# Chunk-parallel tanh RNN followed by a top-2-of-8 gated expert layer

A Trainium2 kernel in Tile, and a series of changes to it. Each change is traced through the code, then its result is given.

The first loop advances the 64 chunks of each of the two sequences together from `S0` to step 63: TensorE adds the recurrent products onto seeded PSUM tiles `acc`, and ScalarE writes the tanh states, the last 16 steps of which go to `hall`. Routing work is queued with `at` and issued by `run` in order of its step number; it computes top-2 weights, sends token rows to DRAM and builds slot indices by one-hot matmuls. The expert loop then walks `units`, gathering 128-token tiles, splitting tokens and weights into high and low parts for the matmuls, and scatter-adding the scaled results into `out`. Overflow tiles are handled by extra units and a runtime loop, and a check of the chunks' start states selects the sequential `stepwise` path when they have not converged. Tile supplies the semaphores and slots, while `pe` and the `InOrder` wrappers pin program order on the engines.

## The inputs

The reference program's inputs, by name, type and shape:

~~~text
x: float32 [2, 1024, 256]
cond_1024: float32 [2, 256]
L0_cond_Wx: float32 [256, 256]
L0_cond_Wh: float32 [256, 256]
L0_cond_b: float32 [256]
L0_ffn_gate_w: float32 [8, 256]
L0_ffn_wg: float32 [8, 1024, 256]
L0_ffn_wu: float32 [8, 1024, 256]
L0_ffn_wd: float32 [8, 256, 1024]
~~~

## The kernel

This version passes the check below.

~~~python
from contextlib import ExitStack
import concourse.bass as bass
import concourse.tile as tile
from concourse import mybir
from concourse.bass import ds
from concourse._compat import with_exitstack
F32 = mybir.dt.float32
F32R = mybir.dt.float32r
F16 = mybir.dt.float16
I32 = mybir.dt.int32
U32 = mybir.dt.uint32
AF = mybir.ActivationFunctionType
ALU = mybir.AluOpType
AX = mybir.AxisListType
PSUM = bass.MemoryType.PSUM
DRAM = bass.MemoryType.DRAM
P = 128
D = 256
NT = 2048
L = 16
R = 16
E = 8
FF = 1024
NIC = FF // P
SPE = NT // P
MT = 4
KO = 3
ROW = D + E
S0 = 8
S16 = 28
GRP = 4
NA = 8
ET = 2
PIECES = (4, 6, 8, 10, 12, 14)
TOL = 2.0**-18
class InOrder:
    def __init__(self, tc, engine):
        self.tc, self.engine = tc, engine
    def __getattr__(self, name):
        f = getattr(self.engine, name)
        return lambda *a, **k: self.tc.keep_in_program_order(f(*a, **k))
@with_exitstack
def rnn_moe(ctx, tc, xT, xrows, h0T, Wx, Wh, b, gw, W, out):
    nc = tc.nc
    pe = tc.keep_in_program_order
    vec, act, pool = (InOrder(tc, e) for e in (nc.vector, nc.scalar, nc.gpsimd))
    cst = ctx.enter_context(tc.tile_pool(name="cst", bufs=1))
    dram = ctx.enter_context(tc.tile_pool(name="dram", bufs=1, space=DRAM))
    ov = ctx.enter_context(tc.tile_pool(name="ov", bufs=1))
    wctx = ctx.enter_context(ExitStack())
    rows_d = dram.tile([NT, ROW], F32, name="rows_d")
    rows_e = dram.tile([NA * P, ROW], F32, name="rows_e")
    ig = cst.tile([P, 2, P + E], F32, name="ig")
    ident = cst.tile([P, P], F32, name="ident")
    iota_i = cst.tile([P, P], I32, name="iota_i")
    iota_f = cst.tile([P, P], F32, name="iota_f")
    part_i = cst.tile([P, R], I32, name="part_i")
    tokp1 = cst.tile([P, R], F32, name="tokp1")
    iota_m = cst.tile([P, P, 2 * GRP], F16, name="iota_m")
    tok16 = cst.tile([P, R, 2], F16, name="tok16")
    trash = cst.tile([P, E * SPE // MT, MT], F32, name="trash").rearrange("p a b -> p (a b)")
    trash_i = cst.tile([P, E * SPE // MT, MT], I32, name="trash_i")
    upper = cst.tile([P, P], F16, name="upper")
    ones16 = cst.tile([P, P], F16, name="ones16")
    base = cst.tile([P, E], F16, name="base")
    last = cst.tile([P, E, SPE - MT], F32, name="last")
    nc.gpsimd.iota(iota_i, pattern=[[1, P]], base=0, channel_multiplier=0)
    nc.gpsimd.iota(part_i, pattern=[[P, R]], base=1, channel_multiplier=1)
    nc.gpsimd.iota(trash_i, pattern=[[0, E * SPE // MT], [P, MT]], base=NT + 1, channel_multiplier=1)
    def constants(part):
        if part == 0:
            vec.tensor_copy(iota_f, iota_i)
            vec.tensor_copy(tokp1, part_i)
            vec.tensor_scalar(ident, iota_f, 1.0, tokp1[:, 0:1], ALU.add, ALU.is_equal)
        elif part == 1:
            vec.tensor_scalar(upper, iota_f, 1.0, tokp1[:, 0:1], ALU.add, ALU.is_gt)
            vec.tensor_copy(ig[:, 0, 0:P], ident)
            vec.tensor_copy(ig[:, 1, E : P + E], ident)
            vec.tensor_copy(iota_m, iota_f.unsqueeze(2).to_broadcast([P, P, 2 * GRP]))
        elif part == 2:
            vec.tensor_copy(tok16, tokp1.unsqueeze(2).to_broadcast([P, R, 2]))
            vec.tensor_copy(trash, trash_i.rearrange("p a b -> p (a b)"))
            vec.memset(ones16, 1.0)
            vec.tensor_scalar(base, iota_f[:, 0:E], float(SPE), None, ALU.mult)
        else:
            v = last.rearrange("p e t -> p (e t)")
            vec.tensor_scalar(v, iota_f[:, 0 : E * (SPE - MT)], float(P), float(MT * P), ALU.mult, ALU.add)
            vec.scalar_tensor_tensor(last, iota_f[:, 0:E].unsqueeze(2).to_broadcast([P, E, SPE - MT]), float(MT * P), last, ALU.mult, ALU.add)
    wpool = wctx.enter_context(tc.tile_pool(name="wpool", bufs=2))
    rawp = wctx.enter_context(tc.tile_pool(name="rawp", bufs=3))
    hidp = wctx.enter_context(tc.tile_pool(name="hidp", bufs=4))
    gp = wctx.enter_context(tc.tile_pool(name="gp", bufs=13))
    rt = wctx.enter_context(tc.tile_pool(name="rt", bufs=2))
    pgu = wctx.enter_context(tc.tile_pool(name="pgu", bufs=4, space=PSUM))
    ptp = wctx.enter_context(tc.tile_pool(name="ptp", bufs=2, space=PSUM))
    py = wctx.enter_context(tc.tile_pool(name="py", bufs=1, space=PSUM))
    def pgu_tile():
        return pgu.tile([P, 512], F32, name="pgu_t", tag="pgu")
    def ptr_tile():
        return ptp.tile([P, 512], F32, name="ptr", tag="ptr")
    def y_tile(i):
        return py.tile([P, 512], F32, name=f"yb{i}")
    def raw_tile():
        return rawp.tile([P, 2048], F32, name="raw", tag="raw")
    def split_tiles():
        t = {}
        for nm in ("gu_g", "gu_u"):
            t[nm] = [wpool.tile([P, 2, FF], F32R, name=f"{nm}{i}", tag=f"{nm}{i}") for i in range(2)]
        t["d"] = [wpool.tile([P, NIC, D], F32R, name=f"wd{i}", tag=f"wd{i}") for i in range(2)]
        return t
    def flat(t):
        return t.rearrange("p a c -> p (a c)")
    NAMES = ("gu_g", "gu_u", "d")
    def split_piece(t, raws, n, eng):
        c, o = n // 2, n % 2 * 1024
        hi, lo = (flat(v)[:, o : o + 1024] for v in t[NAMES[c]])
        raw = raws[c][:, o : o + 1024]
        pe(nc.scalar.copy(hi, raw))
        pe(eng.tensor_tensor(lo, raw, hi.bitcast(F32), ALU.subtract))
    inv = cst.tile([P, P], F32, name="inv")
    gidx = cst.tile([P, P], I32, name="gidx")
    sidx = cst.tile([P, P], I32, name="sidx")
    flags = cst.tile([P, 4], F32, name="flags")
    flags_i = cst.tile([P, 4], I32, name="flags_i")
    inv_e = cst.tile([P, ET], F32, name="inv_e")
    def gather_index(gi, v):
        vec.tensor_scalar(gi, v, -1.0, 0.0, ALU.add, ALU.max)
    def scatter_index(si, v, e_):
        vec.scalar_tensor_tensor(e_, v, 0.0, trash[:, 0 : v.shape[1]], ALU.is_equal, ALU.mult)
        vec.scalar_tensor_tensor(si, v, -1.0, e_, ALU.add, ALU.add)
    early = split_tiles()
    hall = [flat(t).bitcast(F32).rearrange("p (r c) -> p r c", r=R) for t in early["gu_g"]]
    xs = [flat(t).bitcast(F32) for t in early["gu_u"]]
    spare = [flat(t) for t in early["d"]]
    w_first = split_tiles()
    c1 = wctx.enter_context(ExitStack())
    rp = c1.enter_context(tc.tile_pool(name="rp", bufs=1))
    hp = c1.enter_context(tc.tile_pool(name="hp", bufs=3))
    rows2 = ov.tile([P, GRP * ROW], F32, name="rows2")
    wx = rp.tile([P, 2, D], F32, name="wx")
    wh = rp.tile([P, 2, D], F32, name="wh")
    bs = rp.tile([P, 2], F32, name="bs")
    h0 = rp.tile([P, 2, 2], F32, name="h0")
    zl = cst.tile([P, P], F32, name="zl")
    warm = rt.tile([P, 1], F32, name="warm")
    vec.memset(zl, 0.0)
    def load_x(eng, a, c):
        for k in range(2):
            eng.dma_start(xs[k][:, a:c], xT[k * P : (k + 1) * P, a:c])
    nc.sync.dma_start(wx, Wx.rearrange("(k p) h -> p k h", p=P))
    load_x(act, 1024, 1280)
    nc.sync.dma_start(bs, b.rearrange("(j p) -> p j", p=P))
    act.activation(warm, zl[:, 0:1], AF.Tanh)
    for c in range(4):
        constants(c)
    load_x(nc.sync, 1280, 1536)
    nc.sync.dma_start(h0, h0T.rearrange("(k p) b -> p k b", p=P))
    nc.sync.dma_start(wh, Wh.rearrange("(k p) h -> p k h", p=P))
    for a, c in ((1536, 2048), (0, 512), (512, 1024)):
        load_x(nc.sync, a, c)
    gwv = gw.rearrange("(k p) e -> p k e", p=P)
    nc.sync.dma_start(ig[:, 0, P : P + E], gwv[:, 0, :])
    nc.sync.dma_start(ig[:, 1, 0:E], gwv[:, 1, :])
    def start_output():
        nc.sync.dma_start(out[0:NT, :], xrows)
        nc.sync.dma_start(out[NT : NT + MT * P, :], xrows[0 : MT * P, :])
    wh16 = rp.tile([P, 2, D], F16, name="wh16")
    wxs = [rp.tile([P, 2, D], F32R, name=f"wx{i}") for i in range(2)]
    xparts = [
        [spare[0][:, o + i * 512 : o + (i + 1) * 512].rearrange("p (k t) -> p k t", k=2) for i in range(2)]
        for o in (0, 1024)
    ]
    xw = [
        hidp.tile([P, 512], F32R, name=nm, tag=nm).bitcast(F32).rearrange("p (j i t) -> p j i t", j=2, i=2)
        for nm in ("hh", "hl")
        for _ in range(4)
    ]
    acc = [[pgu_tile()[:, 0:P] for j in range(2)] for a in range(2)]
    pos_ps = y_tile(0)[:, 0 : (GRP + 1) * E].rearrange("p (i e) -> p i e", e=E)
    inv_ps = y_tile(1)[:, 0:P]
    def fl(t):
        return t.rearrange("p b q -> p (b q)")
    def bq(t):
        return t.rearrange("p (b q) -> p b q", b=2)
    for _ in range(2):
        for a in range(2):
            for j in range(2):
                pe(nc.tensor.matmul(acc[a][j], lhsT=zl, rhs=zl, start=True, stop=True, skip_group_check=True))
    order = [(S0 // 2 + m) % (R // 2) for m in range(R // 2)]
    def x_first(i):
        r = S0 + i
        pt = ptr_tile()[:, 0 : 2 * P].rearrange("p (j t) -> p j t", j=2)
        for j in range(2):
            for k in range(2):
                pe(nc.tensor.matmul(pt[:, j, :], lhsT=wx[:, k, j * P : (j + 1) * P], rhs=xs[k][:, r * P : (r + 1) * P], start=(k == 0), stop=(k == 1)))
        vec.tensor_tensor(xw[r // 2][:, :, i, :], pt, bs.unsqueeze(2).to_broadcast([P, 2, P]), ALU.add)
    def x_split(n, k, eng, low=pool):
        m = order[n]
        hi, lo = (t[:, k, :] for t in xparts[n % 2])
        x = xs[k][:, m * 2 * P : (m + 1) * 2 * P]
        (act.copy if eng is act else eng.tensor_copy)(hi, x)
        low.tensor_tensor(lo, x, hi.bitcast(F32), ALU.subtract)
    def x_product(n, j):
        m = order[n]
        pt = ptr_tile()[:, 0 : 2 * P]
        ops = [(wxs[a][:, k, j * P : (j + 1) * P], xparts[n % 2][c][:, k, :]) for k in range(2) for a, c in ((0, 0), (1, 0), (0, 1))]
        for i, (l, r) in enumerate(ops):
            pe(nc.tensor.matmul(pt, lhsT=l, rhs=r, start=(i == 0), stop=(i == len(ops) - 1)))
        return pt
    def x_store(n, j, pt):
        vec.tensor_scalar(xw[order[n]][:, j].rearrange("p i t -> p (i t)"), pt, bs[:, j : j + 1], None, ALU.add)
    def seed(s, fresh=None):
        sh = 3 - s // L
        r = s % L
        for j in range(2):
            to = bq(acc[s % 2][j])[:, :, sh:64]
            if j == 1 and fresh is not None:
                vec.tensor_scalar(to, bq(fresh[:, r % 2 * P : (r % 2 + 1) * P])[:, :, 0 : 64 - sh], bs[:, j : j + 1], None, ALU.add)
            else:
                copy = act.copy if j == 1 and s >= 50 else vec.tensor_copy
                copy(to, bq(xw[r // 2][:, j, r % 2, :])[:, :, 0 : 64 - sh])
    early_tiles, late_tiles = [], []
    NV = SPE - MT
    valid = ov.tile([P, E, NV], F32, name="valid")
    eq = ov.tile([P, P - ET], F32, name="eq")
    sel = ov.tile([P, R, E], F16, name="sel")
    hot_space = spare[1].bitcast(F16)
    groups = []
    for g in range(R // GRP):
        o = (g % 2) * 4 * GRP * P
        gr = {"r0": g * GRP, "n": GRP}
        space = rows2 if g == 2 else xs[g % 3 % 2][:, 0 : GRP * ROW]
        gr["rows"] = space.rearrange("p (i c) -> p i c", c=ROW)
        gr["am"], gr["bv"] = (hot_space[:, o + c * 2 * GRP * P : o + (c + 1) * 2 * GRP * P].rearrange("p (m i) -> p m i", m=P) for c in range(2))
        groups.append(gr)
    def route_tile(gr, r):
        i = r - gr["r0"]
        if i == 0:
            gr["mx"] = rt.tile([P, gr["n"], 8], F32, name="mx")
            gr["mi"] = rt.tile([P, gr["n"], 8], U32, name="mi")
        pt = ptr_tile()[:, 0:ROW]
        for k in range(2):
            pe(nc.tensor.matmul(pt[:, k * P : (k + 1) * P + E], lhsT=hall[k][:, r, :], rhs=ig[:, k, :], start=(k == 0), stop=(k == 1), skip_group_check=True))
        act.copy(gr["rows"][:, i, :], pt)
    def route_max(gr, r):
        i = r - gr["r0"]
        lg = gr["rows"][:, i, P : P + E]
        vec.max(gr["mx"][:, i, :], lg)
        vec.max_index(gr["mi"][:, i, :], gr["mx"][:, i, :], lg)
    def route_choice(gr):
        n = gr["n"]
        gr["oh"] = oh = rt.tile([P, n, 2, E], F32, name="oh")
        vec.tensor_tensor(
            oh,
            iota_f[:, 0:E].unsqueeze(1).unsqueeze(1).to_broadcast([P, n, 2, E]),
            gr["mi"][:, :, 0:2].unsqueeze(3).to_broadcast([P, n, 2, E]),
            ALU.is_equal,
        )
        vec.tensor_tensor(sel[:, gr["r0"] : gr["r0"] + n, :], oh[:, :, 0, :], oh[:, :, 1, :], ALU.add)
        gr["dl"] = dl = rt.tile([P, n], F32, name="dl")
        vec.tensor_tensor(dl, gr["mx"][:, :, 1], gr["mx"][:, :, 0], ALU.subtract)
    def rows_out(gr, cs):
        a, b = gr["r0"] * P, (gr["r0"] + gr["n"]) * P
        to = rows_e if b <= NA * P else rows_d
        for o, e in cs:
            nc.sync.dma_start(to[a:b, o:e].rearrange("(i p) c -> p i c", p=P), gr["rows"][:, :, o:e])
    def early_rows(g):
        a, b = g * GRP * P, (g + 1) * GRP * P
        act.dma_start(rows_d[a:b, :], rows_e[a:b, :])
    def route_exp(gr):
        gr["ex"] = rt.tile([P, gr["n"]], F32, name="ex")
        act.activation(gr["ex"], gr["dl"], AF.Exp)
    def route_position(gr):
        n, r0 = gr["n"], gr["r0"]
        w = n + 1
        ops = [(ones16, base.unsqueeze(1).to_broadcast([P, w, E]), pos_ps), (upper, sel[:, r0 : r0 + n, :], pos_ps[:, 0:n, :])]
        for r in range(r0 + n):
            m = max(0, r - r0 + 1)
            ops.append((ones16, sel[:, r : r + 1, :].to_broadcast([P, w - m, E]), pos_ps[:, m:w, :]))
        for m, (l, x, o) in enumerate(ops):
            pe(nc.tensor.matmul(
                o.rearrange("p i e -> p (i e)"), lhsT=l, rhs=x,
                start=(m == 0), stop=(m == len(ops) - 1), skip_group_check=True))
    def route_code(gr):
        n = gr["n"]
        rows = route_rows(gr)
        tmp = rt.tile([P, n, 2, E], F32, name="tmp")
        next(rows)
        vec.tensor_tensor(tmp, gr["oh"], pos_ps[:, 0:n, :].unsqueeze(2).to_broadcast([P, n, 2, E]), ALU.mult)
        code = rt.tile([P, n, 2], F32, name="code")
        next(rows)
        vec.tensor_reduce(code, tmp, AX.X, ALU.add)
        next(rows)
        big = 1.5 * 2.0**23 * P
        vv = rt.tile([P, n, 2], F32, name="vv")
        vec.tensor_scalar(vv, code, 0.5 - P / 2, big, ALU.add, ALU.add)
        gr["v16"] = v16 = rt.tile([P, n, 2], F16, name="v16")
        vec.tensor_scalar(v16, vv, -big, 1.0 / P, ALU.add, ALU.mult)
        gr["m16"] = m16 = rt.tile([P, n, 2], F16, name="m16")
        vec.scalar_tensor_tensor(m16, v16, -float(P), code, ALU.mult, ALU.add)
        if gr["r0"] + n == NA:
            vec.tensor_scalar(gap, pos_ps[:, n, 0:1], -1.0 / P, float(ET), ALU.mult, ALU.add)
            vec.tensor_scalar(base[:, 0:1], gap, 0.0, None, ALU.max)
    gap = ov.tile([P, 1], F32, name="gap")
    def route_onehot(gr, part):
        n, r0 = gr["n"], gr["r0"]
        sh = [P, P, 2 * n]
        def row(t):
            return t.rearrange("p i c -> p (i c)").unsqueeze(1).to_broadcast(sh)
        if part == 0:
            vec.tensor_tensor(gr["bv"], iota_m[:, :, 0 : 2 * n], row(gr["v16"]), ALU.is_equal)
        elif part == 1:
            eng = pool if gr["slow"] else vec
            eng.tensor_tensor(gr["bv"], gr["bv"], row(tok16[:, r0 : r0 + n, :]), ALU.mult)
        else:
            vec.tensor_tensor(gr["am"], iota_m[:, :, 0 : 2 * n], row(gr["m16"]), ALU.is_equal)
    def route_slots(gr, i):
        for c in range(2):
            first = gr["r0"] + i == 0 and c == 0
            last = gr["r0"] + i == R - 1 and c == 1
            pe(nc.tensor.matmul(inv_ps, lhsT=gr["am"][:, :, 2 * i + c], rhs=gr["bv"][:, :, 2 * i + c], start=first, stop=last, skip_group_check=True))
    def route_rows(gr):
        n, ex = gr["n"], gr["ex"]
        sm = rt.tile([P, n], F32, name="sm")
        vec.tensor_scalar(sm, ex, 1.0, None, ALU.add)
        yield
        pr = rt.tile([P, n, 2], F32, name="pr")
        vec.reciprocal(pr[:, :, 0], sm)
        yield
        vec.tensor_tensor(pr[:, :, 1], ex, pr[:, :, 0], ALU.mult)
        ohp = rt.tile([P, n, 2, E], F32, name="ohp")
        pool.tensor_tensor(ohp, gr["oh"], pr.unsqueeze(3).to_broadcast([P, n, 2, E]), ALU.mult)
        pool.tensor_tensor(gr["rows"][:, :, P : P + E], ohp[:, :, 0, :], ohp[:, :, 1, :], ALU.add)
        yield
    def gather(idx, rows=rows_d):
        xg = gp.tile([P, ROW], F32, name="xg")
        nc.gpsimd.indirect_dma_start(
            out=xg, out_offset=None, in_=rows[:, :],
            in_offset=bass.IndirectOffsetOnAxis(ap=idx, axis=0),
        )
        return xg
    def scatter(idx, y):
        return nc.gpsimd.indirect_dma_start(
            out=out[:, :], out_offset=bass.IndirectOffsetOnAxis(ap=idx, axis=0),
            in_=y, in_offset=None, compute_op=ALU.add,
        )
    def early_slots():
        vec.tensor_copy(inv_e, inv_ps[:, 0:ET])
        gather_index(gidx[:, 0:ET], inv_e)
        eq_e = rt.tile([P, ET], F32, name="eq_e")
        scatter_index(sidx[:, 0:ET], inv_e, eq_e)
        early_tiles.extend(gather(gidx[:, i : i + 1], rows_e) for i in range(ET))
    def all_slots():
        gather_index(gidx[:, ET:P], inv_ps[:, ET:P])
        vec.tensor_copy(inv, inv_ps)
        late_tiles.extend(gather(gidx[:, i : i + 1]) for i in range(ET, MT))
        vec.tensor_tensor(valid, pos_ps[:, GRP, :].unsqueeze(2).to_broadcast([P, E, NV]), last, ALU.is_gt)
        scatter_index(sidx[:, ET:P], inv[:, ET:P], eq)
    first_raws = [{}, {}]
    def first_load(e, c):
        first_raws[e][c] = raw_tile()
        nc.sync.dma_start(first_raws[e][c], W[e][:, c * 2048 : (c + 1) * 2048])
    def first_weights(c, o):
        hi, lo = (flat(v) for v in w_first[NAMES[c]])
        raw = first_raws[0][c]
        cc = slice(o, o + 512)
        if c == 0:
            pool.tensor_copy(hi[:, cc], raw[:, cc])
        else:
            act.copy(hi[:, cc], raw[:, cc])
        (pool if c == 0 else vec).tensor_tensor(lo[:, cc], raw[:, cc], hi[:, cc].bitcast(F32), ALU.subtract)
    todo = {}
    def at(step, f, *args):
        todo.setdefault(step, []).append(lambda: f(*args))
    def run(step):
        for t in sorted(t for t in todo if t <= step):
            for f in todo.pop(t):
                f()
    for c in range(3):
        at(16 + c, first_load, 0, c)
        at(36 + 4 * c, first_load, 1, c)
        for o in range(4):
            at((22, 29, 37)[c] + 2 * o, first_weights, c, 512 * o)
    at(28, start_output)
    for g, gr in enumerate(groups):
        gr["slow"] = g != 1
        t0 = 48 + gr["r0"] + gr["n"]
        for r in range(gr["r0"], gr["r0"] + gr["n"]):
            at(r + 49, route_tile, gr, r)
            at(min(r + 50, 64), route_max, gr, r)
        if g == R // GRP - 1:
            at(64, route_choice, gr)
            at(64.1, route_exp, gr)
            at(64.1, act.activation, warm, zl[:, 0:1], AF.Silu)
            at(64, rows_out, gr, ((0, P), (P + E, ROW)))
            at(64.12, route_position, gr)
            at(64.12, route_code, gr)
            at(64.12, rows_out, gr, ((P, P + E),))
            at(64.15, route_onehot, gr, 0)
            at(64.15, route_onehot, gr, 1)
            at(64.3, route_onehot, gr, 2)
            for i in range(gr["n"]):
                at(66.6, route_slots, gr, i)
            continue
        at(t0 + 1, route_choice, gr)
        at(t0 + 1.5, route_exp, gr)
        at(t0 + 2, route_position, gr)
        at(t0 + 2, route_code, gr)
        at(t0 + 1.5, rows_out, gr, ((0, P), (P + E, ROW)))
        at(t0 + 2, rows_out, gr, ((P, P + E),))
        at(t0 + 3, route_onehot, gr, 0)
        at(t0 + 3, route_onehot, gr, 1)
        at((t0 + 4, t0 + 3, t0 + 4.15)[g], route_onehot, gr, 2)
        for i in range(gr["n"]):
            at(t0 + (5.5, 4.5, 5.15)[g], route_slots, gr, i)
    at(60.5, early_slots)
    at(66.6, early_rows, 0)
    at(66.6, early_rows, 1)
    at(66.6, all_slots)
    inj = {}
    for s, q in ((15, 2), (31, 1), (47, 0)):
        t = rp.tile([P, 2, 2, 64], F16 if s + 1 < S16 else F32, name=f"inj{s}")
        inj[s] = (t, q)
        if q:
            nc.gpsimd.memset(t[:, :, :, 0:q], 0.0)
        for k in range(2):
            nc.gpsimd.tensor_copy(t[:, k, :, q], h0[:, k, :])
    vec.tensor_copy(flat(wxs[0]), flat(wx))
    vec.tensor_tensor(flat(wxs[1]), flat(wx), flat(wxs[0]).bitcast(F32), ALU.subtract)
    for k in range(2):
        x_split(1, k, act, (vec, pool)[k])
    x_first(0)
    vec.tensor_copy(wh16, wh)
    x_first(1)
    seed(S0 + 1)
    x_store(1, 0, x_product(1, 0))
    prev = None
    for s in range(S0, 64):
        if s > S0:
            blocks = [(0, 0), (1, 0), (0, 1), (1, 1)] if s % 2 == 0 else [(0, 0), (0, 1), (1, 0), (1, 1)]
            w = wh16 if s < S16 else wh
            for i, (j, k) in enumerate(blocks):
                if i == 2:
                    run(s - 0.5)
                pe(nc.tensor.matmul(acc[s % 2][j], lhsT=w[:, k, j * P : (j + 1) * P], rhs=prev[k], start=False, stop=True, skip_group_check=True))
        n, late = (s - S0 + 3) // 2, None
        if n < R // 2:
            pt = x_product(n, (s - S0 + 3) % 2)
            if s % 2 == 0:
                late = n, 1, pt
            else:
                x_store(n, 0, pt)
        elif s < S16:
            pt = ptr_tile()[:, 0:P]
            for _ in range(2):
                pe(nc.tensor.matmul(pt, lhsT=zl, rhs=zl, start=True, stop=True))
        q0 = 0
        if s in inj:
            t, q = inj[s]
            q0 = q + 1
            dst = [t[:, k] for k in range(2)]
        elif s >= 48:
            dst = [bq(hall[k][:, s - 48, :]) for k in range(2)]
        else:
            half = s + 1 < S16
            t = hp.tile([P, 2, 2, 64], F16 if half else F32, name="h16" if half else "h32")
            dst = [t[:, k] for k in range(2)]
        if s == S0:
            q0 = 3 - s // L
            pool.memset(t[:, :, :, 0:q0], 0.0)
        for j in range(2):
            x = bq(xw[s // 2][:, j, s % 2, :])[:, :, 0 : 64 - q0] if s == S0 else bq(acc[s % 2][j])[:, :, q0:64]
            act.activation(dst[j][:, :, q0:64], x, AF.Tanh)
        prev = [fl(d) for d in dst]
        if s + 2 < 64:
            seed(s + 2, late and late[2])
        if late:
            x_store(*late)
        if s == S0:
            for k in range(2):
                x_split(2, k, act)
        n = (s - S0 + 6) // 2
        if n < R // 2:
            x_split(n, (s - S0) % 2, act)
        run(s)
    df = ov.tile([P, 2, 2, 63], F32, name="df")
    for k in range(2):
        vec.tensor_tensor(df[:, k], inj[47][0][:, k, :, 1:64], bq(hall[k][:, L - 1, :])[:, :, 0:63], ALU.subtract)
    c1.close()
    rank = ov.tile([P, E, NV], F32, name="rank")
    one = ov.tile([P, E, NV], F32, name="one")
    okm = ov.tile([P, 1], F32, name="okm")
    okh = ov.tile([P, 1], F16, name="okh")
    def starts_flag(ps):
        pe(nc.tensor.matmul(ps, lhsT=ones16, rhs=okh, start=True, stop=True))
        vec.tensor_scalar(flags[:, 0:1], ps, P - 0.5, None, ALU.is_lt)
    def starts_check():
        vec.tensor_tensor(df, df, df, ALU.mult)
        vec.tensor_scalar(df, df, TOL * TOL, None, ALU.is_le)
        vec.tensor_reduce(okm, df, AX.XYZ, ALU.min)
        vec.tensor_copy(okh, okm)
    def rank_tables():
        vec.memset(one, 1.0)
        vec.tensor_tensor_scan(flat(rank), flat(one), flat(valid), 0.0, ALU.mult, ALU.add)
        for c in range(2):
            vec.tensor_scalar(flags[:, 1 + c : 2 + c], rank[:, E - 1, NV - 1 : NV], -float(KO + c), 0.0, ALU.add, ALU.max)
        vec.tensor_tensor(flags[:, 3:4], flags[:, 0:1], flags[:, 1:2], ALU.add)
        vec.tensor_copy(flags_i, flags)
    def extra_tables(pool, kth, n):
        sh = [P, n, E, NV]
        bc = lambda t: t.unsqueeze(1).to_broadcast(sh)
        hit = pool.tile(sh, F32, name="hit")
        scr = pool.tile(sh, F32, name="scr")
        oinv = pool.tile([P, n], F32, name="oinv")
        oe = pool.tile([P, n], F32, name="oe")
        oeq = pool.tile([P, n], F32, name="oeq")
        oe_i = pool.tile([P, n], I32, name="oe_i")
        gi = pool.tile([P, n], I32, name="ogidx")
        si = pool.tile([P, n], I32, name="osidx")
        oh = pool.tile([P, n, E], F32, name="ooh")
        vec.tensor_tensor(hit, bc(rank), kth.unsqueeze(2).unsqueeze(2).to_broadcast(sh), ALU.is_equal)
        vec.tensor_tensor(hit, hit, bc(valid), ALU.mult)
        yield
        vec.tensor_tensor(scr, hit, bc(inv.rearrange("p (e j) -> p e j", e=E)[:, :, MT:SPE]), ALU.mult)
        vec.tensor_reduce(oinv, scr, AX.XY, ALU.add)
        yield
        vec.tensor_tensor(scr, hit, iota_f[:, 0:E].unsqueeze(1).unsqueeze(3).to_broadcast(sh), ALU.mult)
        vec.tensor_reduce(oe, scr, AX.XY, ALU.add)
        vec.tensor_copy(oe_i, oe)
        yield
        gather_index(gi, oinv)
        scatter_index(si, oinv, oeq)
        vec.tensor_tensor(oh, iota_f[:, 0:E].unsqueeze(1).to_broadcast([P, n, E]), oe.unsqueeze(2).to_broadcast([P, n, E]), ALU.is_equal)
        yield gi, si, oe_i, oh
    with ExitStack() as c2:
        yp = c2.enter_context(tc.tile_pool(name="yp", bufs=4))
        exp_ = c2.enter_context(tc.tile_pool(name="extra", bufs=2))
        xp = c2.enter_context(tc.tile_pool(name="xp", bufs=2))
        def token_parts(n):
            return [xp.tile([P, 2, n * P], F32R, name=f"{nm}{n}") for nm in ("xhi", "xlo")]
        def transpose_tokens(x, tiles, which, ks):
            pt = ptr_tile()[:, 0 : len(ks) * len(which) * P].rearrange("p (k i c) -> p k i c", k=len(ks), i=len(which))
            for m, k in enumerate(ks):
                for j, i in enumerate(which):
                    pe(nc.tensor.transpose(pt[:, m, j, :], tiles[i][:, k * (P + E) : k * (P + E) + P], ident))
            c = slice(which[0] * P, (which[-1] + 1) * P)
            kk = slice(ks[0], ks[-1] + 1)
            pf = pt.rearrange("p k i c -> p k (i c)")
            hi, lo = (t[:, kk, c] for t in x)
            ordered = tiles is early_tiles
            (act if ordered else nc.scalar).copy(hi, pf)
            (vec if ordered else nc.vector).tensor_tensor(lo, pf, hi.bitcast(F32), ALU.subtract)
        def products(lhs_rhs, pt=None, terms=((0, 0), (1, 0), (0, 1)), first=True):
            if pt is None:
                pt = pgu_tile()
            for i, j in terms:
                for n, (a, b) in enumerate(lhs_rhs):
                    pe(nc.tensor.matmul(
                        pt, lhsT=a[i], rhs=b[j],
                        start=(first and i + j + n == 0), stop=(j == 1 and n == len(lhs_rhs) - 1), skip_group_check=True))
            return pt
        def gated(pg, pu):
            g = hidp.tile([P, 512], F32, name="g", bufs=2)[:, 0 : pg.shape[1]]
            nc.scalar.activation(g, pg, AF.Silu)
            nc.vector.tensor_tensor(g, g, pu, ALU.mult)
            return g
        def halves(src):
            n = src.shape[1]
            hh = hidp.tile([P, 512], F32R, name="hh")
            hl = hidp.tile([P, 512], F32R, name="hl") if n == 512 else hh[:, n : 2 * n]
            hh = hh[:, 0:n]
            nc.scalar.copy(hh, src)
            nc.vector.tensor_tensor(hl, src, hh.bitcast(F32), ALU.subtract)
            return hh, hl
        def pick(ts, k, c):
            return [t[:, k, c] for t in ts]
        class Unit:
            def __init__(u, e=None, t0=0, nt=MT, tiles=None, tab=None, k=0):
                u.main = e is not None
                u.tiles = [] if tiles is None else tiles
                u.e, u.tab, u.k = e, tab, k
                u.t0, u.nt = (t0, nt) if u.main else (0, 1)
                u.steps = NIC if u.main else 2
                u.hid, u.w, u.x, u.added = {}, None, None, []
                u.banks = lambda: [y_tile(i) for i in range(2 if u.nt == MT else 1)]
            def gather(u):
                if u.main:
                    sl = [slice(u.e * SPE + i, u.e * SPE + i + 1) for i in range(u.t0, u.t0 + u.nt)]
                    u.idx = [sidx[:, c] for c in sl]
                    if not u.tiles:
                        u.tiles.extend(gather(gidx[:, c]) for c in sl)
                    u.comb = [t[:, P + u.e : P + u.e + 1] for t in u.tiles]
                    return
                gi, si = u.tab[:2]
                u.idx = [si[:, u.k : u.k + 1]]
                u.tiles = [gather(gi[:, u.k : u.k + 1])]
            def load(u, c):
                if c == 0:
                    u.raws = {}
                    if u.main:
                        u.src = W[u.e]
                    else:
                        e = nc.values_load(u.tab[2][0:1, u.k : u.k + 1], engines=[mybir.EngineType.SP], min_val=0, max_val=E - 1)
                        u.src = W[ds(e, 1)].rearrange("a p c -> p (a c)")
                u.raws[c] = raw_tile()
                nc.sync.dma_start(u.raws[c], u.src[:, c * 2048 : (c + 1) * 2048])
            def piece(u, n, eng, after=None):
                if n == 0:
                    u.w = split_tiles()
                split_piece(u.w, u.raws, n, eng)
                if after is not None and n % 2 == 1:
                    after.load(n // 2)
            def turn(u):
                if u.x is None:
                    u.x = token_parts(u.nt)
                if u.nt < MT:
                    for i in range(u.nt):
                        transpose_tokens(u.x, u.tiles, [i], [0, 1])
                else:
                    for k in range(2):
                        transpose_tokens(u.x, u.tiles, range(u.nt), [k])
                if not u.main:
                    t = exp_.tile([P, E], F32, name="cmt")
                    pe(nc.vector.tensor_tensor(t, u.tiles[0][:, P : P + E], u.tab[3][:, u.k, :], ALU.mult))
                    cm = exp_.tile([P, 1], F32, name="cm")
                    pe(nc.vector.tensor_reduce(cm, t, AX.X, ALU.add))
                    u.comb = [cm]
            def front(u, s, between=None):
                w, x = u.w, u.x
                if u.main:
                    c = slice(s * P, (s + 1) * P)
                    n = u.nt * P
                    pt = [None, None]
                    if n == 256:
                        t = pgu_tile()
                        pt = [t[:, 0:n], t[:, n : 2 * n]]
                    pairs = [[(pick(w[nm], k, c), pick(x, k, slice(0, n))) for k in range(2)] for nm in NAMES[:2]]
                    if between is None:
                        pg, pu = (products(ab, p) for ab, p in zip(pairs, pt))
                    else:
                        pg, pu = (products(ab, p, ((0, 0), (1, 0)), ab is pairs[0]) for ab, p in zip(pairs, pt))
                        between()
                        for ab, p in zip(pairs, (pg, pu)):
                            products(ab, p, ((0, 1),))
                else:
                    c = slice(s * 512, (s + 1) * 512)
                    a = slice(0, P)
                    pg, pu = (products([(pick(x, k, a), pick(w[nm], k, c)) for k in range(2)]) for nm in NAMES[:2])
                u.hid[s] = pg, pu
            def gate(u, s):
                u.hid[s] = gated(*u.hid[s])
                if u.main:
                    u.hid[s] = halves(u.hid[s])
            def middle(u, s):
                if not u.main:
                    pt = ptr_tile()
                    for i in range(4):
                        c = slice(i * P, (i + 1) * P)
                        pe(nc.tensor.transpose(pt[:, c], u.hid[s][:, c], ident))
                    u.hid[s] = halves(pt)
            def back(u, s, which=range(4)):
                if s == 0:
                    ys = [t.rearrange("p (m d) -> p m d", d=D) for t in u.banks()]
                    per = -(-u.nt // len(ys))
                    u.y = [(ys[i // per][:, i % per, :], i % per == 0) for i in range(u.nt)]
                h = u.hid[s]
                wd = u.w["d"]
                for i in range(u.nt if u.main else 4):
                    if i not in which:
                        continue
                    ic, m = (s, i) if u.main else (4 * s + i, 0)
                    yt, first = u.y[m]
                    for n, (a, b) in enumerate(((0, 0), (0, 1), (1, 0))):
                        pe(nc.tensor.matmul(
                            yt, lhsT=h[a][:, i * P : (i + 1) * P], rhs=wd[b][:, ic, :],
                            start=(ic == 0 and first and n == 0), stop=(ic == NIC - 1 and n == 2), skip_group_check=True))
                if s == u.steps - 1:
                    for i in range(u.nt):
                        if i not in which:
                            continue
                        y = yp.tile([P, D], F32, name="y")
                        nc.scalar.activation(y, u.y[i][0], AF.Copy, scale=u.comb[i])
                        ins = scatter(u.idx[i], y).ins
                        for o in u.added:
                            tc.declare_no_dep(ins, o, reason="a unit's tiles add to different rows")
                        u.added.append(ins)
        tables = extra_tables(ov, iota_f[:, 1 : KO + 2], KO + 1)
        units = [Unit(e=0, nt=ET, tiles=early_tiles), Unit(e=0, t0=ET, nt=MT - ET, tiles=late_tiles)]
        units[0].gather()
        units[0].banks = lambda: [pgu_tile()]
        units[0].w = units[1].w = w_first
        x4 = token_parts(MT)
        for i in range(2):
            units[i].x = [t[:, :, i * ET * P : (i + 1) * ET * P] for t in x4]
        for e in range(1, E):
            units.append(Unit(e=e))
            if E - 1 - KO <= e < E - 1:
                units.append(Unit(k=e - (E - 1 - KO)))
        units[2].raws = first_raws[1]
        units[-1].banks = lambda: [y_tile(0), ptr_tile(), y_tile(1), ptr_tile()]
        steps = [(i, s) for i, u in enumerate(units) for s in range(u.steps)]
        spare = Unit(k=KO)
        units.append(spare)
        done = []
        ahead = 2
        def piece(i, n, eng):
            units[i].piece(n, eng, units[i + 1] if i + 1 < len(units) else None)
        run(64)
        for n in range(len(steps)):
            i, s = steps[n]
            u = units[i]
            if n == 0:
                u.turn()
                run(64.1)
            u.front(s, (lambda: run(64.12)) if n == 0 else None)
            run(64 + n + 0.15)
            u.gate(s)
            done.append((u, s))
            run(64 + n + 0.3)
            if n == 16:
                starts_check()
            elif n == 20:
                starts_flag(ptr_tile()[:, 0:1])
                rank_tables()
            elif 22 <= n < 26:
                tab = next(tables)
                for v in units:
                    v.tab = tab
            if n in PIECES:
                piece(2, PIECES.index(n), nc.vector)
            if s < 2 and i > 2:
                piece(i, 4 + s, nc.vector if u.main else nc.gpsimd)
            if i + 1 < len(units):
                if u.main and s == 2 and i > 0:
                    while ahead < len(units) and ahead <= i + 2 and (ahead == i + 1 or not units[i + 1].main):
                        units[ahead].gather()
                        ahead += 1
                if u.main and 2 <= s < 6 and i > 1:
                    piece(i + 1, s - 2, nc.vector)
                if not u.main:
                    piece(i + 1, 2 * s, nc.vector)
                    piece(i + 1, 2 * s + 1, nc.vector)
                if units[i + 1] is not spare and ((u.main and s == 6) or (not u.main and s == 0)):
                    if i == 0:
                        units[1].gather()
                    units[i + 1].turn()
            if 1 <= n <= len(steps):
                u, s = done[n - 1]
                u.middle(s)
            if 2 <= n < len(steps) - 2:
                u, s = done[n - 2]
                u.back(s)
            run(64 + n + 0.6)
        s = NIC - 4
        for i, which in ((s, range(4)), (s + 1, (0,)), (s + 2, (0,)), (s + 1, (1,)), (s + 3, (0,)), (s + 2, (1,)), (s + 3, (1,))):
            u.back(i, which)
        for t in (2, 3):
            for i in range(s + 1, NIC):
                u.back(i, (t,))
        spare.piece(4, nc.vector)
        spare.piece(5, nc.vector)
        def alone(u):
            u.turn()
            for s in range(2):
                u.front(s)
                u.gate(s)
            for s in range(2):
                u.middle(s)
                u.back(s)
        kc = ov.tile([P, 1], F32, name="kc")
        nc.vector.memset(kc, float(KO + 1))
        more = nc.values_load(flags_i[0:1, 1:2], min_val=0, max_val=E * NV)
        with tc.If(more > 0):
            alone(spare)
            rest = nc.values_load(flags_i[0:1, 2:3], min_val=0, max_val=E * NV)
            with tc.For_i(0, rest, 1):
                nc.vector.tensor_scalar(kc, kc, 1.0, None, ALU.add)
                *_, tab = extra_tables(exp_, kc, 1)
                u = Unit(tab=tab)
                u.gather()
                for c in range(3):
                    u.load(c)
                for n in range(6):
                    u.piece(n, nc.vector)
                alone(u)
    wctx.close()
    redo = nc.values_load(flags_i[0:1, 0:1], min_val=0, max_val=1)
    with tc.If(redo > 0):
        stepwise(tc, xT, xrows, h0T, Wx, Wh, b, W, out, ig, iota_f)
@with_exitstack
def stepwise(ctx, tc, xT, xrows, h0T, Wx, Wh, b, W, out, ig, iota_f):
    nc = tc.nc
    fp = ctx.enter_context(tc.tile_pool(name="fp", bufs=1))
    fw = ctx.enter_context(tc.tile_pool(name="fw", bufs=2))
    pa = ctx.enter_context(tc.tile_pool(name="pa", bufs=2, space=PSUM))
    xs = fp.tile([P, 2, NT], F32, name="fxs")
    wx = fp.tile([P, 2, D], F32, name="fwx")
    wh = fp.tile([P, 2, D], F32, name="fwh")
    bs = fp.tile([P, 2], F32, name="fbs")
    xw = fp.tile([P, 2, R, 2, 64], F32, name="fxw")
    hall = fp.tile([P, 2, R, 2, 64], F32, name="fhall")
    hs = fp.tile([P, 2, R, 2], F32, name="fhs")
    yacc = fp.tile([P, R, D], F32, name="fyacc")
    nc.sync.dma_start(xs, xT.rearrange("(k p) t -> p k t", p=P))
    nc.sync.dma_start(wx, Wx.rearrange("(k p) h -> p k h", p=P))
    nc.sync.dma_start(wh, Wh.rearrange("(k p) h -> p k h", p=P))
    nc.sync.dma_start(bs, b.rearrange("(j p) -> p j", p=P))
    nc.sync.dma_start(hs[:, :, R - 1, :], h0T.rearrange("(k p) b -> p k b", p=P))
    nc.sync.dma_start(yacc, xrows.rearrange("(r p) d -> p r d", p=P))
    for j in range(2):
        for g in range(4):
            pt = pa.tile([P, 512], F32, name="fpt")
            for k in range(2):
                nc.tensor.matmul(pt, lhsT=wx[:, k, j * P : (j + 1) * P], rhs=xs[:, k, g * 512 : (g + 1) * 512], start=(k == 0), stop=(k == 1))
            nc.vector.tensor_scalar(xw[:, j, 4 * g : 4 * g + 4].rearrange("p r b q -> p (r b q)"), pt, bs[:, j : j + 1], None, ALU.add)
    with tc.For_i(0, 64, 1) as q:
        xq = fw.tile([P, 2, R, 2], F32, name="fxq")
        nc.vector.tensor_copy(xq, xw[:, :, :, :, ds(q, 1)].rearrange("p j r b o -> p j r (b o)"))
        for r in range(R):
            pt = pa.tile([P, 2, 2], F32, name="fph")
            for j in range(2):
                for k in range(2):
                    nc.tensor.matmul(pt[:, j, :], lhsT=wh[:, k, j * P : (j + 1) * P], rhs=hs[:, k, (r - 1) % R, :], start=(k == 0), stop=(k == 1))
            pre = fw.tile([P, 2, 2], F32, name="fpre")
            nc.vector.tensor_tensor(pre, pt, xq[:, :, r, :], ALU.add)
            nc.scalar.activation(hs[:, :, r, :], pre, AF.Tanh)
        nc.vector.tensor_copy(hall[:, :, :, :, ds(q, 1)].rearrange("p j r b o -> p j r (b o)"), hs)
    hv = hall.rearrange("p k r b q -> p k (r b q)")
    comb = fp.tile([P, R, E], F32, name="fcomb")
    for r in range(R):
        lg = fw.tile([P, E], F32, name="flg")
        pt = pa.tile([P, E], F32, name="fpl")
        for k in range(2):
            nc.tensor.matmul(pt, lhsT=hv[:, k, r * P : (r + 1) * P], rhs=ig[:, k, (1 - k) * P : (1 - k) * P + E], start=(k == 0), stop=(k == 1))
        nc.vector.tensor_copy(lg, pt)
        mx = fw.tile([P, 8], F32, name="fmx")
        mi = fw.tile([P, 8], U32, name="fmi")
        mif = fw.tile([P, 2], F32, name="fmif")
        nc.vector.max(mx, lg)
        nc.vector.max_index(mi, mx, lg)
        nc.vector.tensor_copy(mif, mi[:, 0:2])
        pr = fw.tile([P, 4], F32, name="fpr")
        nc.vector.tensor_tensor(pr[:, 2:3], mx[:, 1:2], mx[:, 0:1], ALU.subtract)
        nc.scalar.activation(pr[:, 3:4], pr[:, 2:3], AF.Exp)
        nc.vector.tensor_scalar(pr[:, 2:3], pr[:, 3:4], 1.0, None, ALU.add)
        nc.vector.reciprocal(pr[:, 0:1], pr[:, 2:3])
        nc.vector.tensor_tensor(pr[:, 1:2], pr[:, 3:4], pr[:, 0:1], ALU.mult)
        oh = fw.tile([P, 2, E], F32, name="foh")
        for c in range(2):
            nc.vector.tensor_scalar(oh[:, c, :], iota_f[:, 0:E], mif[:, c : c + 1], pr[:, c : c + 1], ALU.is_equal, ALU.mult)
        nc.vector.tensor_tensor(comb[:, r, :], oh[:, 0, :], oh[:, 1, :], ALU.add)
    ec = fp.tile([P, 1], F32, name="fec")
    nc.vector.memset(ec, -1.0)
    with tc.For_i(0, E, 1) as e:
        w = fp.tile([P, 3 * NT], F32, name="fw_e")
        nc.sync.dma_start(w, W[ds(e, 1)].rearrange("a p c -> p (a c)"))
        nc.vector.tensor_scalar(ec, ec, 1.0, None, ALU.add)
        ohe = fw.tile([P, E], F32, name="fohe")
        nc.vector.tensor_scalar(ohe, iota_f[:, 0:E], ec, None, ALU.is_equal)
        cw = fw.tile([P, R, E], F32, name="fcw")
        nc.vector.tensor_tensor(cw, comb, ohe.unsqueeze(1).to_broadcast([P, R, E]), ALU.mult)
        ce = fw.tile([P, R], F32, name="fce")
        nc.vector.tensor_reduce(ce, cw, AX.X, ALU.add)
        for g in range(4):
            hid = fw.tile([P, NIC, 512], F32, name="fhid")
            for ic in range(NIC):
                gu = []
                for m in range(2):
                    pt = pa.tile([P, 512], F32, name="fpt")
                    for k in range(2):
                        o = m * 2 * FF + k * FF + ic * P
                        nc.tensor.matmul(pt, lhsT=w[:, o : o + P], rhs=hv[:, k, g * 512 : (g + 1) * 512], start=(k == 0), stop=(k == 1))
                    gu.append(pt)
                nc.scalar.activation(hid[:, ic, :], gu[0], AF.Silu)
                nc.vector.tensor_tensor(hid[:, ic, :], hid[:, ic, :], gu[1], ALU.mult)
            for i in range(4):
                r = 4 * g + i
                pt = pa.tile([P, D], F32, name="fpy")
                for ic in range(NIC):
                    o = 4 * FF + ic * D
                    nc.tensor.matmul(pt, lhsT=hid[:, ic, i * P : (i + 1) * P], rhs=w[:, o : o + D], start=(ic == 0), stop=(ic == NIC - 1))
                nc.vector.scalar_tensor_tensor(yacc[:, r, :], pt, ce[:, r : r + 1], yacc[:, r, :], ALU.mult, ALU.add)
    nc.sync.dma_start(out[0:NT, :].rearrange("(r p) d -> p r d", p=P), yacc)
_INS = ["xT", "xrows", "h0T", "Wx", "Wh", "b", "gw", "W"]
def kernel(x, cond_1024, L0_cond_Wx, L0_cond_Wh, L0_cond_b, L0_ffn_gate_w, L0_ffn_wg, L0_ffn_wu, L0_ffn_wd):
    import numpy as _np
    import concourse.bacc as _bacc
    import concourse.tile as _tile
    from concourse import mybir as _mybir
    from concourse.bass_utils import run_bass_kernel_spmd as _run
    x = _np.asarray(x)
    xr = x.reshape(2, 64, L, D)
    up = lambda w: _np.asarray(w).reshape(E, FF, 2, P).transpose(0, 3, 2, 1).reshape(E, P, 2 * FF)
    dn = _np.asarray(L0_ffn_wd).reshape(E, D, NIC, P).transpose(0, 3, 2, 1).reshape(E, P, NIC * D)
    ins = {
        "xT": xr.transpose(3, 2, 0, 1).reshape(D, NT),
        "xrows": xr.transpose(2, 0, 1, 3).reshape(NT, D),
        "h0T": _np.asarray(cond_1024).T,
        "Wx": L0_cond_Wx,
        "Wh": L0_cond_Wh,
        "b": L0_cond_b,
        "gw": _np.asarray(L0_ffn_gate_w).T,
        "W": _np.concatenate([up(L0_ffn_wg), up(L0_ffn_wu), dn], axis=2),
    }
    nc = _bacc.Bacc("TRN2", target_bir_lowering=False, num_devices=1)
    arrays, args = {}, []
    for name in _INS:
        a = _np.ascontiguousarray(ins[name])
        arrays[f"in_{name}_dram"] = a
        args.append(nc.dram_tensor(f"in_{name}_dram", a.shape, _mybir.dt.from_np(a.dtype), kind="ExternalInput").ap())
    out = nc.dram_tensor("out_0_dram", (NT + MT * P, D), _mybir.dt.float32, kind="ExternalOutput").ap()
    with _tile.TileContext(nc) as tc:
        rnn_moe(tc, *args, out)
    r = _run(nc, [arrays], core_ids=[0])
    got = r.results[0]["out_0_dram"][:NT]
    return _np.ascontiguousarray(got.reshape(L, 2, 64, D).transpose(1, 2, 0, 3).reshape(2, 1024, D))
~~~

## The check

Each version is built for the chip and then run in the instruction-level simulator with its race detector on. The run must end, and the outputs must be finite and agree with the reference within bounds. A version can fail by a data race (a PSUM bank conflict among them), a semaphore race, a deadlock, NaN or inf, wrong values, a read of memory that it has not written, or a refusal by the build. The simulator fills memory that was never written with NaN and refuses most reads of bytes that still belong to an earlier tile. Tile gives a tile its slot at its first write; tiles of one tag take their slots in the order in which the code first writes them, while other ready work may be reordered; a deadlock over slots is found when the kernel is built.

## Change 1, to the kernel above

This one passes the check and is taken as given; a later change starts from it.

~~~diff
--- before.py
+++ after.py
@@ -133,6 +133,22 @@
     xs = [flat(t).bitcast(F32) for t in early["gu_u"]]
     spare = [flat(t) for t in early["d"]]
     w_first = split_tiles()
+    xp = wctx.enter_context(tc.tile_pool(name="xp", bufs=2))
+    def token_parts(pool, n):
+        return [pool.tile([P, 2, n * P], F32R, name=f"{nm}{n}") for nm in ("xhi", "xlo")]
+    def transpose_tokens(x, tiles, which, ks, pt=None, engines=(nc.scalar, nc.vector)):
+        n = len(ks) * len(which) * P
+        pt = ptr_tile()[:, 0:n] if pt is None else pt[:, 0:n]
+        pt = pt.rearrange("p (k i c) -> p k i c", k=len(ks), i=len(which))
+        for m, k in enumerate(ks):
+            for j, i in enumerate(which):
+                pe(nc.tensor.transpose(pt[:, m, j, :], tiles[i][:, k * (P + E) : k * (P + E) + P], ident))
+        c = slice(which[0] * P, (which[-1] + 1) * P)
+        kk = slice(ks[0], ks[-1] + 1)
+        pf = pt.rearrange("p k i c -> p k (i c)")
+        hi, lo = (t[:, kk, c] for t in x)
+        engines[0].copy(hi, pf)
+        engines[1].tensor_tensor(lo, pf, hi.bitcast(F32), ALU.subtract)
     c1 = wctx.enter_context(ExitStack())
     rp = c1.enter_context(tc.tile_pool(name="rp", bufs=1))
     hp = c1.enter_context(tc.tile_pool(name="hp", bufs=3))
@@ -222,6 +238,7 @@
     early_tiles, late_tiles = [], []
     NV = SPE - MT
     valid = ov.tile([P, E, NV], F32, name="valid")
+    gap = ov.tile([P, 1], F32, name="gap")
     eq = ov.tile([P, P - ET], F32, name="eq")
     sel = ov.tile([P, R, E], F16, name="sel")
     hot_space = spare[1].bitcast(F16)
~~~

## Change 2, on top of change 1

~~~diff
--- before.py
+++ after.py
@@ -33,6 +33,7 @@
 ET = 2
 PIECES = (4, 6, 8, 10, 12, 14)
 TOL = 2.0**-18
+SLOW = (0, 2)
 class InOrder:
     def __init__(self, tc, engine):
         self.tc, self.engine = tc, engine
@@ -238,7 +239,6 @@
     early_tiles, late_tiles = [], []
     NV = SPE - MT
     valid = ov.tile([P, E, NV], F32, name="valid")
-    gap = ov.tile([P, 1], F32, name="gap")
     eq = ov.tile([P, P - ET], F32, name="eq")
     sel = ov.tile([P, R, E], F16, name="sel")
     hot_space = spare[1].bitcast(F16)
@@ -281,9 +281,9 @@
         to = rows_e if b <= NA * P else rows_d
         for o, e in cs:
             nc.sync.dma_start(to[a:b, o:e].rearrange("(i p) c -> p i c", p=P), gr["rows"][:, :, o:e])
-    def early_rows(g):
+    def early_rows(g, eng):
         a, b = g * GRP * P, (g + 1) * GRP * P
-        act.dma_start(rows_d[a:b, :], rows_e[a:b, :])
+        eng.dma_start(rows_d[a:b, :], rows_e[a:b, :])
     def route_exp(gr):
         gr["ex"] = rt.tile([P, gr["n"]], F32, name="ex")
         act.activation(gr["ex"], gr["dl"], AF.Exp)
@@ -362,11 +362,14 @@
             in_=y, in_offset=None, compute_op=ALU.add,
         )
     def early_slots():
+        gather_index(gidx[:, 0:ET], inv_ps[:, 0:ET])
         vec.tensor_copy(inv_e, inv_ps[:, 0:ET])
-        gather_index(gidx[:, 0:ET], inv_e)
         eq_e = rt.tile([P, ET], F32, name="eq_e")
         scatter_index(sidx[:, 0:ET], inv_e, eq_e)
         early_tiles.extend(gather(gidx[:, i : i + 1], rows_e) for i in range(ET))
+    x4 = token_parts(xp, MT)
+    def early_turn(i):
+        transpose_tokens(x4, early_tiles, [i], [0, 1], pgu_tile(), (act, vec))
     def all_slots():
         gather_index(gidx[:, ET:P], inv_ps[:, ET:P])
         vec.tensor_copy(inv, inv_ps)
@@ -400,7 +403,7 @@
             at((22, 29, 37)[c] + 2 * o, first_weights, c, 512 * o)
     at(28, start_output)
     for g, gr in enumerate(groups):
-        gr["slow"] = g != 1
+        gr["slow"] = g in SLOW
         t0 = 48 + gr["r0"] + gr["n"]
         for r in range(gr["r0"], gr["r0"] + gr["n"]):
             at(r + 49, route_tile, gr, r)
@@ -420,19 +423,21 @@
                 at(66.6, route_slots, gr, i)
             continue
         at(t0 + 1, route_choice, gr)
-        at(t0 + 1.5, route_exp, gr)
-        at(t0 + 2, route_position, gr)
-        at(t0 + 2, route_code, gr)
+        at(t0 + (1.5, 1.5, 1.9)[g], route_exp, gr)
+        at(t0 + (2, 2, 2.5)[g], route_position, gr)
+        at(t0 + (2, 2, 2.5)[g], route_code, gr)
         at(t0 + 1.5, rows_out, gr, ((0, P), (P + E, ROW)))
-        at(t0 + 2, rows_out, gr, ((P, P + E),))
-        at(t0 + 3, route_onehot, gr, 0)
-        at(t0 + 3, route_onehot, gr, 1)
+        at(t0 + (2, 2, 2.5)[g], rows_out, gr, ((P, P + E),))
+        at(t0 + (3, 3, 4.05)[g], route_onehot, gr, 0)
+        at(t0 + (3, 3, 4.05)[g], route_onehot, gr, 1)
         at((t0 + 4, t0 + 3, t0 + 4.15)[g], route_onehot, gr, 2)
         for i in range(gr["n"]):
-            at(t0 + (5.5, 4.5, 5.15)[g], route_slots, gr, i)
-    at(60.5, early_slots)
-    at(66.6, early_rows, 0)
-    at(66.6, early_rows, 1)
+            at(t0 + (6, 4.9, 6.6)[g], route_slots, gr, i)
+    at(60.95, early_slots)
+    at(64, early_turn, 0)
+    at(64, early_turn, 1)
+    at(56, early_rows, 0, nc.sync)
+    at(64.9, early_rows, 1, act)
     at(66.6, all_slots)
     inj = {}
     for s, q in ((15, 2), (31, 1), (47, 0)):
@@ -536,12 +541,15 @@
         si = pool.tile([P, n], I32, name="osidx")
         oh = pool.tile([P, n, E], F32, name="ooh")
         vec.tensor_tensor(hit, bc(rank), kth.unsqueeze(2).unsqueeze(2).to_broadcast(sh), ALU.is_equal)
+        yield
         vec.tensor_tensor(hit, hit, bc(valid), ALU.mult)
         yield
         vec.tensor_tensor(scr, hit, bc(inv.rearrange("p (e j) -> p e j", e=E)[:, :, MT:SPE]), ALU.mult)
+        yield
         vec.tensor_reduce(oinv, scr, AX.XY, ALU.add)
         yield
         vec.tensor_tensor(scr, hit, iota_f[:, 0:E].unsqueeze(1).unsqueeze(3).to_broadcast(sh), ALU.mult)
+        yield
         vec.tensor_reduce(oe, scr, AX.XY, ALU.add)
         vec.tensor_copy(oe_i, oe)
         yield
@@ -552,21 +560,6 @@
     with ExitStack() as c2:
         yp = c2.enter_context(tc.tile_pool(name="yp", bufs=4))
         exp_ = c2.enter_context(tc.tile_pool(name="extra", bufs=2))
-        xp = c2.enter_context(tc.tile_pool(name="xp", bufs=2))
-        def token_parts(n):
-            return [xp.tile([P, 2, n * P], F32R, name=f"{nm}{n}") for nm in ("xhi", "xlo")]
-        def transpose_tokens(x, tiles, which, ks):
-            pt = ptr_tile()[:, 0 : len(ks) * len(which) * P].rearrange("p (k i c) -> p k i c", k=len(ks), i=len(which))
-            for m, k in enumerate(ks):
-                for j, i in enumerate(which):
-                    pe(nc.tensor.transpose(pt[:, m, j, :], tiles[i][:, k * (P + E) : k * (P + E) + P], ident))
-            c = slice(which[0] * P, (which[-1] + 1) * P)
-            kk = slice(ks[0], ks[-1] + 1)
-            pf = pt.rearrange("p k i c -> p k (i c)")
-            hi, lo = (t[:, kk, c] for t in x)
-            ordered = tiles is early_tiles
-            (act if ordered else nc.scalar).copy(hi, pf)
-            (vec if ordered else nc.vector).tensor_tensor(lo, pf, hi.bitcast(F32), ALU.subtract)
         def products(lhs_rhs, pt=None, terms=((0, 0), (1, 0), (0, 1)), first=True):
             if pt is None:
                 pt = pgu_tile()
@@ -629,7 +622,7 @@
                     after.load(n // 2)
             def turn(u):
                 if u.x is None:
-                    u.x = token_parts(u.nt)
+                    u.x = token_parts(xp if u.main else exp_, u.nt)
                 if u.nt < MT:
                     for i in range(u.nt):
                         transpose_tokens(u.x, u.tiles, [i], [0, 1])
@@ -706,7 +699,6 @@
         units[0].gather()
         units[0].banks = lambda: [pgu_tile()]
         units[0].w = units[1].w = w_first
-        x4 = token_parts(MT)
         for i in range(2):
             units[i].x = [t[:, :, i * ET * P : (i + 1) * ET * P] for t in x4]
         for e in range(1, E):
@@ -727,7 +719,6 @@
             i, s = steps[n]
             u = units[i]
             if n == 0:
-                u.turn()
                 run(64.1)
             u.front(s, (lambda: run(64.12)) if n == 0 else None)
             run(64 + n + 0.15)
@@ -739,7 +730,7 @@
             elif n == 20:
                 starts_flag(ptr_tile()[:, 0:1])
                 rank_tables()
-            elif 22 <= n < 26:
+            elif 22 <= n < 29:
                 tab = next(tables)
                 for v in units:
                     v.tab = tab
~~~

The change moves `x4` and the transposes of `early_tiles` ahead of the expert loop, retimes routing steps, and splits `extra_tables` into more stages. Two things are to be checked: whether the outer `xp` fits in SBUF beside `rp` and `hp`, and whether the tiles `early_turn` takes from `pgu` are first written only after the `acc` tiles have had their last use.

While `rp` and `hp` are open, bytes per partition are as follows, each tile rounded up to 32. `cst` takes 8,960, `ov` 10,688, `wpool` 98,304 (six tags, two 8,192-byte slots each), `rawp` 24,576, `hidp` 20,480, `gp` 13,728 and `rt` 2,688. `xp` adds `xhi4` and `xlo4`, 4,096 bytes in two slots each, so 16,384. `rp` takes 11,840 and `hp` 4,608. The sum is 212,256. The Trainium skill's page "SBUF — State Buffer" leaves 224 − 16 KiB, which is about 208 KiB, so `xp` fits.

The four `acc` tiles occupy all four `pgu` slots. Their last readers are the Tanh calls of `s` = 62 and 63, and `if s + 2 < 64` ends seeding at `s` = 61. Inside the loop `run(s)` reaches only 63, so both `at(64, early_turn, ...)` entries are issued by the `run(64)` after it. Their transposes are the new tiles' first writes. They wait for slots whose accessors are all issued already and depend on nothing later.

For group 2, the `rows_out` of columns `P` to `P + E` moves to `t0 + 2.5` together with `route_code` and is queued after it.

Verdict: it passes the check.

Result: the version passed the check.

## Change 3, on top of change 2

~~~diff
--- before.py
+++ after.py
@@ -121,8 +121,8 @@
     inv = cst.tile([P, P], F32, name="inv")
     gidx = cst.tile([P, P], I32, name="gidx")
     sidx = cst.tile([P, P], I32, name="sidx")
-    flags = cst.tile([P, 4], F32, name="flags")
-    flags_i = cst.tile([P, 4], I32, name="flags_i")
+    flags = cst.tile([P, 3], F32, name="flags")
+    flags_i = cst.tile([P, 3], I32, name="flags_i")
     inv_e = cst.tile([P, ET], F32, name="inv_e")
     def gather_index(gi, v):
         vec.tensor_scalar(gi, v, -1.0, 0.0, ALU.add, ALU.max)
@@ -239,6 +239,7 @@
     early_tiles, late_tiles = [], []
     NV = SPE - MT
     valid = ov.tile([P, E, NV], F32, name="valid")
+    gap = ov.tile([P, 1], F32, name="gap")
     eq = ov.tile([P, P - ET], F32, name="eq")
     sel = ov.tile([P, R, E], F16, name="sel")
     hot_space = spare[1].bitcast(F16)
@@ -318,7 +319,6 @@
         if gr["r0"] + n == NA:
             vec.tensor_scalar(gap, pos_ps[:, n, 0:1], -1.0 / P, float(ET), ALU.mult, ALU.add)
             vec.tensor_scalar(base[:, 0:1], gap, 0.0, None, ALU.max)
-    gap = ov.tile([P, 1], F32, name="gap")
     def route_onehot(gr, part):
         n, r0 = gr["n"], gr["r0"]
         sh = [P, P, 2 * n]
@@ -526,7 +526,6 @@
         vec.tensor_tensor_scan(flat(rank), flat(one), flat(valid), 0.0, ALU.mult, ALU.add)
         for c in range(2):
             vec.tensor_scalar(flags[:, 1 + c : 2 + c], rank[:, E - 1, NV - 1 : NV], -float(KO + c), 0.0, ALU.add, ALU.max)
-        vec.tensor_tensor(flags[:, 3:4], flags[:, 0:1], flags[:, 1:2], ALU.add)
         vec.tensor_copy(flags_i, flags)
     def extra_tables(pool, kth, n):
         sh = [P, n, E, NV]
~~~

The change drops the sum in column 3 of `flags`, narrows `flags` and `flags_i` to three columns, and allocates `gap` earlier. Two things are to be checked: whether every column that `vec.tensor_copy(flags_i, flags)` reads has been written by then, and whether every remaining index into `flags` and `flags_i`, the `values_load` calls included, stays within three columns.

`flags` is now three columns wide, and `vec.tensor_copy(flags_i, flags)` reads all three. Column 0 is written by `vec.tensor_scalar(flags[:, 0:1], ps, P - 0.5, None, ALU.is_lt)` in `starts_flag`. Columns 1 and 2 are written in `rank_tables` through `flags[:, 1 + c : 2 + c]` for `c` = 0 and 1. At `n == 20` the code calls `starts_flag` and then `rank_tables`. All four instructions go through `vec`, which keeps program order, and Tile tracks the copy's reads of the earlier writes. Every byte of the copy's source is therefore written before it runs.

The remaining indices are `flags_i[0:1, 1:2]` for `more`, `flags_i[0:1, 2:3]` for `rest` and `flags_i[0:1, 0:1]` for `redo`. The largest bound is 3, equal to the width. The one explicit index of column 3, in the removed sum, wrote `flags[:, 3:4]`, and no `values_load` took that column.

`gap` remains a single tile of its name in `ov`; `route_code` writes it before reading it for `base[:, 0:1]`.

Verdict: it passes the check.

Result: the version passed the check.

## Change 4, on top of change 2

~~~diff
--- before.py
+++ after.py
@@ -362,8 +362,8 @@
             in_=y, in_offset=None, compute_op=ALU.add,
         )
     def early_slots():
-        gather_index(gidx[:, 0:ET], inv_ps[:, 0:ET])
         vec.tensor_copy(inv_e, inv_ps[:, 0:ET])
+        gather_index(gidx[:, 0:ET], inv_e)
         eq_e = rt.tile([P, ET], F32, name="eq_e")
         scatter_index(sidx[:, 0:ET], inv_e, eq_e)
         early_tiles.extend(gather(gidx[:, i : i + 1], rows_e) for i in range(ET))
@@ -423,18 +423,18 @@
                 at(66.6, route_slots, gr, i)
             continue
         at(t0 + 1, route_choice, gr)
-        at(t0 + (1.5, 1.5, 1.9)[g], route_exp, gr)
+        at(t0 + 1.5, route_exp, gr)
         at(t0 + (2, 2, 2.5)[g], route_position, gr)
         at(t0 + (2, 2, 2.5)[g], route_code, gr)
         at(t0 + 1.5, rows_out, gr, ((0, P), (P + E, ROW)))
-        at(t0 + (2, 2, 2.5)[g], rows_out, gr, ((P, P + E),))
+        at(t0 + 2, rows_out, gr, ((P, P + E),))
         at(t0 + (3, 3, 4.05)[g], route_onehot, gr, 0)
         at(t0 + (3, 3, 4.05)[g], route_onehot, gr, 1)
         at((t0 + 4, t0 + 3, t0 + 4.15)[g], route_onehot, gr, 2)
         for i in range(gr["n"]):
-            at(t0 + (6, 4.9, 6.6)[g], route_slots, gr, i)
+            at(t0 + (5.5, 4.9, 6.6)[g], route_slots, gr, i)
     at(60.95, early_slots)
-    at(64, early_turn, 0)
+    at(63.9, early_turn, 0)
     at(64, early_turn, 1)
     at(56, early_rows, 0, nc.sync)
     at(64.9, early_rows, 1, act)
@@ -541,15 +541,12 @@
         si = pool.tile([P, n], I32, name="osidx")
         oh = pool.tile([P, n, E], F32, name="ooh")
         vec.tensor_tensor(hit, bc(rank), kth.unsqueeze(2).unsqueeze(2).to_broadcast(sh), ALU.is_equal)
-        yield
         vec.tensor_tensor(hit, hit, bc(valid), ALU.mult)
         yield
         vec.tensor_tensor(scr, hit, bc(inv.rearrange("p (e j) -> p e j", e=E)[:, :, MT:SPE]), ALU.mult)
-        yield
         vec.tensor_reduce(oinv, scr, AX.XY, ALU.add)
         yield
         vec.tensor_tensor(scr, hit, iota_f[:, 0:E].unsqueeze(1).unsqueeze(3).to_broadcast(sh), ALU.mult)
-        yield
         vec.tensor_reduce(oe, scr, AX.XY, ALU.add)
         vec.tensor_copy(oe_i, oe)
         yield
@@ -730,7 +727,7 @@
             elif n == 20:
                 starts_flag(ptr_tile()[:, 0:1])
                 rank_tables()
-            elif 22 <= n < 29:
+            elif 22 <= n < 26:
                 tab = next(tables)
                 for v in units:
                     v.tab = tab
~~~

The change retimes several routing steps and `early_turn`, makes the early gather index read `inv_e`, and merges stages of `extra_tables`. Two things are to be checked: whether `extra_tables` reaches its final `yield` within the steps `22 <= n < 26`, and whether for each group `rows_out` of columns `P` to `P + E` is issued after `route_code` has put the weights in `gr["rows"]`.

`extra_tables` now stops at four yields: after the product with `valid`, after the reduce into `oinv`, after the copy into `oe_i`, and at `yield gi, si, oe_i, oh`. The steps 22, 23, 24 and 25 make four `next(tables)` calls, so `tab` is the full tuple at `n` = 25. Its first user, the load of the first extra unit, comes at `n` = 35. This place holds.

`rows_out` of columns `P` to `P + E` is queued at `t0 + 2` for each of the first three groups, while `route_code` is queued at `t0 + (2, 2, 2.5)[g]`. For groups 0 and 1 both fall on the same step of the group, with `route_code` appended first. For group 2, `t0` is 60: `run(62)` issues the DMA, and `route_code` follows at 62.5, inside `s` = 63.

At 62 those columns of `rows2` still hold the logits that `act.copy(gr["rows"][:, i, :], pt)` put there. The Pool write of the weights is ordered behind the DMA's read. Rows 1024 to 1535 of `rows_d` therefore keep logits, and `u.comb` scales those tokens' expert outputs by a logit instead of a softmax weight.

Verdict: it gives wrong values.

Result: the version gave wrong values.

~~~text
output 0 (2, 1024, 256): relative error 9.312e-02 (under 2e-2 is asked for); farthest at (0, 890, 147): -3.327694892883301 for -0.9597930908203125
~~~

## Change 5, on top of change 2

~~~diff
--- before.py
+++ after.py
@@ -31,7 +31,7 @@
 GRP = 4
 NA = 8
 ET = 2
-PIECES = (4, 6, 8, 10, 12, 14)
+PIECES = (3, 5, 7, 9, 11, 13)
 TOL = 2.0**-18
 SLOW = (0, 2)
 class InOrder:
@@ -239,6 +239,7 @@
     early_tiles, late_tiles = [], []
     NV = SPE - MT
     valid = ov.tile([P, E, NV], F32, name="valid")
+    gap = ov.tile([P, 1], F32, name="gap")
     eq = ov.tile([P, P - ET], F32, name="eq")
     sel = ov.tile([P, R, E], F16, name="sel")
     hot_space = spare[1].bitcast(F16)
@@ -318,7 +319,6 @@
         if gr["r0"] + n == NA:
             vec.tensor_scalar(gap, pos_ps[:, n, 0:1], -1.0 / P, float(ET), ALU.mult, ALU.add)
             vec.tensor_scalar(base[:, 0:1], gap, 0.0, None, ALU.max)
-    gap = ov.tile([P, 1], F32, name="gap")
     def route_onehot(gr, part):
         n, r0 = gr["n"], gr["r0"]
         sh = [P, P, 2 * n]
@@ -526,7 +526,6 @@
         vec.tensor_tensor_scan(flat(rank), flat(one), flat(valid), 0.0, ALU.mult, ALU.add)
         for c in range(2):
             vec.tensor_scalar(flags[:, 1 + c : 2 + c], rank[:, E - 1, NV - 1 : NV], -float(KO + c), 0.0, ALU.add, ALU.max)
-        vec.tensor_tensor(flags[:, 3:4], flags[:, 0:1], flags[:, 1:2], ALU.add)
         vec.tensor_copy(flags_i, flags)
     def extra_tables(pool, kth, n):
         sh = [P, n, E, NV]
~~~

The change starts each `PIECES` weight split one step earlier, allocates `gap` sooner, and removes the sum written to `flags[:, 3:4]`. Two things are to be checked: whether the `early` tiles' last readers are issued before `units[2]` first writes its `split_tiles`, and whether every column of `flags` that `vec.tensor_copy(flags_i, flags)` reads has been written.

`wpool` has two slots per tag; `early` and `w_first` fill them, so `units[2]` takes over the slots of `early` from `n` = 3. Its first writes go to the `gu_g` tags, which held `hall`; the last readers are the `df` subtraction and `route_tile` for `r` = 15, issued by `run(64)`. The `gu_u` tags follow at `n` = 7, after group 3's `rows_out` at 64.12. The `d` tags follow at `n` = 11, after `route_slots` at 66.6. All those readers are issued first, so this place holds.

`flags` is still `[P, 4]`. `starts_flag` writes column 0, and the loop over `c` in `rank_tables` writes columns 1 and 2. The removed line was the sole writer of `flags[:, 3:4]`. At `n == 20`, `vec.tensor_copy(flags_i, flags)` reads all four columns, and the last 4 bytes of each partition's 16 were never written.

The simulator refuses that read. No output depends on that column, because the `values_load` calls on `flags_i` take only columns 0, 1 and 2.

Verdict: it reads memory that it has not written, or goes out of bounds.

Result: the version read memory that it had not written, or went out of bounds.

~~~text
RuntimeError: Attempt to read data for sbuf tensor flags_109 (id: 23) accessed memory that's partially uninitialized
~~~
